# A change to a kernel

A Trainium2 kernel in raw Bass. Each change is traced through the code before it is run; then its result is given, and at the end why.

## The inputs

From the reference program:

~~~python
kernel_name = 'mk_perceiver_d1_seqx_r4_f0b60f'
~~~

The reference program's inputs, by name, type and shape:

~~~text
x: float32 [64, 32, 256]
ctx_768: float32 [64, 257, 192]
L0_xattn_Wq: float32 [256, 256]
L0_xattn_bq: float32 [256]
L0_xattn_Wk: float32 [192, 256]
L0_xattn_bk: float32 [256]
L0_xattn_Wv: float32 [192, 256]
L0_xattn_bv: float32 [256]
L0_xattn_Wo: float32 [256, 256]
L0_xattn_bo: float32 [256]
L0_attn_Wr: float32 [256, 2]
L0_attn_br: float32 [2]
L0_attn_step_bias: float32 [3]
L0_attn_ln1_g: float32 [256]
L0_attn_ln1_b: float32 [256]
L0_attn_ln2_g: float32 [256]
L0_attn_ln2_b: float32 [256]
L0_attn_ls1: float32 [256]
L0_attn_ls2: float32 [256]
L0_attn_Wqkv: float32 [256, 768]
L0_attn_Wout: float32 [256, 256]
L0_attn_Wgate: float32 [256, 256]
L0_attn_Win_ssm: float32 [256, 512]
L0_attn_conv_w: float32 [256, 1, 4]
L0_attn_conv_b: float32 [256]
L0_attn_Wout_ssm: float32 [256, 256]
L0_attn_Wg: float32 [256, 8]
L0_attn_W1: float32 [8, 256, 512]
L0_attn_W2: float32 [8, 512, 256]
L0_attn_W3: float32 [8, 256, 512]
L0_ffn_Wr: float32 [256, 8]
L0_ffn_br: float32 [8]
L0_ffn_W1: float32 [8, 256, 1024]
L0_ffn_b1: float32 [8, 1024]
L0_ffn_W2: float32 [8, 1024, 256]
L0_ffn_b2: float32 [8, 256]
~~~

## The kernel

This version passes the check below. Parts that the changes do not touch are left out, as marked.

~~~python
from contextlib import ExitStack
import numpy as np
import concourse.bass as bass
from concourse import mybir
F32 = mybir.dt.float32
I32 = mybir.dt.int32
U32 = mybir.dt.uint32
F32R = mybir.dt.float32r
ALU = mybir.AluOpType
ACT = mybir.ActivationFunctionType
AXX = mybir.AxisListType.X
P = 128
B, L, D = 64, 32, 256
S, DC = 257, 192
H, HD = 16, 16
N = B * L
T = N // P
SE = S + 1
G = 4
# ... lines 20 to 22 left out
class Mem:
    def __init__(self, nc, st, clear=False):
        self.nc, self.st, self.sems = nc, st, []
        if clear:
            st.callback(self.clear)
    def clear(self):
        self.nc.clear_and_free_semaphores(self.sems)
        self.nc.all_engine_barrier()
    def sb(self, name, shape, dt=F32):
        return self.st.enter_context(self.nc.sbuf_tensor(name, shape, dt))
    def ps(self, name, shape, dt=F32):
        return self.st.enter_context(self.nc.psum_tensor(name, shape, dt))
    def sem(self, name):
        self.sems.append(self.nc.alloc_semaphore(name))
        return self.sems[-1]
class Early:
    def __init__(self, mem, pre):
        self.mem, self.pre, self.loads, self.tensors = mem, pre, [], {}
        self.loaded = mem.sem(pre + "loaded")
# ... lines 42 to 45 left out
        self.total = 16 * len(self.loads)
    def load(self, sp):
        for dst, src in self.loads:
            sp.dma_start(dst, src).then_inc(self.loaded, 16)
# ... lines 50 to 89 left out
def query_phase(nc, io, xs, qs, finite, o, xw, csum, eps, load_early):
    with ExitStack() as st:
        p = Mem(nc, st)
        ident = p.sb("qa_ident", [P, P])
# ... lines 94 to 103 left out
        tp = p.ps("qa_tp", [P, 2, 2, 4 * P])
# ... lines 105 to 120 left out
        def _(sp):
            for c in range(4):
                sp.dma_start(xs[:, 4 * c:4 * c + 4, :],
                             io["x"].rearrange("(t p) d -> p t d", p=P)[:, 4 * c:4 * c + 4, :]).then_inc(x_loaded[c], 16)
                if c == 1:
                    sp.dma_start(ident[:], io["c_ident"]).then_inc(w_loaded, 16)
# ... lines 127 to 132 left out
        def _(pool):
# ... lines 134 to 140 left out
            pool.wait_ge(xw.loaded, xw.total)
# ... lines 142 to 154 left out
        def _(dve):
            HT = T // 2
            def measure(c):
                dve.wait_ge(x_loaded[c], 16)
                for t in range(4 * c, 4 * c + 4):
                    dve.bn_stats(stats[:, t, :], xs[:, t, :]).then_inc(stats_ready, 1)
# ... lines 161 to 185 left out
            def store_turned(c):
                if c >= 2:
                    dve.wait_ge(qp_ready, 2 * c - 2)
                for k in range(2):
                    dve.wait_ge(tp_ready, 2 * c + k + 1)
                    dve.tensor_copy(xnT[:, c % 2, k, :], tp[:, c % 2, k, :]).then_inc(xnT_ready, 1)
# ... lines 192 to 212 left out
        def _(act):
# ... lines 214 to 220 left out
            for c in range(4):
                if c == 1:
                    act.wait_ge(xw.loaded, xw.total)
# ... lines 224 to 227 left out
                if c == 2:
# ... lines 229 to 232 left out
                    for b in range(2):
                        for k in range(2):
                            act.activation(o["cs"][:, b, 0, k, 0:S], o["ctx"][:, 0, k, b, :], ACT.Copy,
                                           accum_out=csum[:, k, b:b + 1]).then_inc(o["ch_ready"], 1)
# ... lines 237 to 264 left out
        return p.sems
def cross_attention_weights(io, m):
# ... lines 267 to 270 left out
    for name, shape in (("bk", [P, 2]), ("c_ident", [P, P]), ("c_istack", [P, L]), ("c_mask4s", [P, 4]),
                        ("c_mask64", [P, 64])):
        w.add(name, shape, (whole, io[name]))
    w.add("c_maskj", [B, 4, D], (whole, io["c_maskj"]))
    w.add("bv", [P, 2], (whole, io["bv"]))
    w.add("bo", [P, D], (whole, io["bo"].partition_broadcast(P)))
# ... lines 277 to 283 stand in the diff
        wk, wv, bk, bo, cl = w["Wk"], w["Wv"], w["bk"], w["bo"], w["ctx_last"]
        ident, istack, mask64, maskj = w["c_ident"], w["c_istack"], w["c_mask64"], w["c_maskj"]
        wks, wvs, ctx, cs, v, qbd = [o[n] for n in ("wks", "wvs", "ctx", "cs", "v", "qbd")]
# ... lines 287 to 289 left out
        mx = p.sb("xa_mx", [P, 2, G])
        nm = p.sb("xa_nm", [P, 2, G])
        pr = p.sb("xa_pr", [P, 2, G, S])
        pT = p.sb("xa_pT", [P, 2, G, 2, P])
        plast = p.sb("xa_plast", [P, 2, G])
        total = p.sb("xa_total", [P, 2, G])
        rinv = p.sb("xa_rinv", [P, 2, G])
        om = p.sb("xa_om", [P, 2, D])
        tl = p.sb("xa_tl", [P, D])
        ol = p.sb("xa_ol", [P, D])
        on = p.sb("xa_on", [P, D])
        kvp = p.ps("xa_kvp", [P, 2, 512])
        sc = p.ps("xa_sc", [P, G, 512])
        ptp = p.ps("xa_ptp", [P, 512])
        ob = p.ps("xa_ob", [P, 512])
        OT = 260
        xs_ready = p.sem("xa_xs_ready")
        eps_set = o["eps_set"]
# ... lines 308 to 316 left out
        kl_ready = p.sem("xa_kl_ready")
# ... lines 318 to 322 left out
        v_ready = p.sem("xa_v_ready")
        q_ready = o["q_ready"]
        s_ready = p.sem("xa_s_ready")
        clip_ready = p.sem("xa_clip_ready")
        mean_ready = p.sem("xa_mean_ready")
        mean_stored = p.sem("xa_mean_stored")
# ... lines 329 to 336 left out
        om_ready = p.sem("xa_om_ready")
        tl_ready = p.sem("xa_tl_ready")
        ol_ready = p.sem("xa_ol_ready")
# ... lines 340 to 345 stand in the diff
                step(b, b % 2, b // 2 % 2)
        def static(b):
            return isinstance(b, int)
        @block.sync
        def _(sp):
            def load_last(b, slot):
                sp.dma_start(vb[:, slot, :], vlx[bass.ds(b, 1), :, :].rearrange("b j d -> (b j) d").unsqueeze(1)
                             .to_broadcast([4, L, D])).then_inc(vb_loaded[slot], 16)
            sp.wait_ge(vl_ready, 1)
            sp.dma_start(vlx, vl[:]).then_inc(vlx_written, 16)
# ... lines 356 to 368 left out
        def _(pe):
            pe.wait_ge(w.loaded, w.total)
            def project_k(b, par, h):
                if h == 0:
                    pe.wait_ge(cr_ready, b + 1)
                    pe.wait_ge(kl_ready, b * 2)
                else:
                    pe.wait_ge(v_ready, b)
# ... lines 377 to 383 left out
            def project_v(b, par):
                pe.wait_ge(kl_ready, b * 2 + 1)
# ... lines 386 to 394 left out
            def scores(b, par):
                pe.wait_ge(q_ready, b * 2 + 2)
                for h in range(2):
                    pe.wait_ge(kl_ready, b * 2 + h + 1)
                    if not (static(b) and b == 0):
                        pe.wait_ge(clip_ready, b * 4 + (2 * h - 2))
                    for n, (a, c) in enumerate(((0, 0), (0, 1), (1, 0))):
                        for j in range(2):
                            rows = slice(64 * j, 64 * j + 64)
# ... lines 404 to 406 left out
            def turn(b, par, h):
                pe.wait_ge(exp_ready, b * 4 + (2 * h + 2))
                pe.wait_ge(pT_ready, b * 2 + h)
                for g in (2 * h, 2 * h + 1):
                    for t in range(2):
                        c = (2 * (g % 2) + t) * P
                        mm = pe.transpose(ptp[:, c:c + P], pr[:, par, g, P * t:P * t + P], ident[:])
                mm.then_inc(ptp_ready, 1)
            def values(b, par, vs, h):
                pe.wait_ge(pT_ready, b * 2 + (h + 1))
                for g in (2 * h, 2 * h + 1):
                    for t in range(2):
                        for j in range(2):
                            mm = pe.matmul(ob[64 * j:64 * j + 64, 33 * g:33 * g + 33], pT[:, par, g, t, 64 * j:64 * j + 64],
                                           v[:, vs, t, g, j, :], start=(g == 0 and t == 0),
                                           stop=(g == G - 1 and t == 1), skip_group_check=True)
                if h == 1:
                    mm.then_inc(o_ready, 1)
            def turn_output(b, par):
                pe.wait_ge(on_ready, b + 1)
                pe.wait_ge(oT_stored, b)
                for h in range(2):
                    for c in (0, 64):
# ... lines 430 to 441 stand in the diff
                    project_k(b + 2, par, 0)
                if not static(b) or b >= 1:
                    turn(b - 1, 1 - par, 1)
# ... lines 445 to 454 left out
            pe.matmul(ptp[0:B, 0:D], cl[:, 0, :], wv[:, 0, :], start=True, stop=False)
            pe.matmul(ptp[0:B, 0:D], cl[0:64, 1, :], wv[0:64, 1, :], start=False, stop=True).then_inc(vlp_ready, 1)
            project_v(0, 0)
# ... lines 458 to 473 stand in the diff
            def queries(b, par):
                if not (static(b) and b < 2):
                    pool.wait_ge(s_ready, b * 2 - 2)
                spread_queries(pool, o, w, qs, b, par)
            def groups(a):
                return a.rearrange("p (g c) -> p g c", g=G)
            def spread(a):
                return a.unsqueeze(2).to_broadcast([P, G, 64])
# ... lines 482 to 501 left out
            def step(b, par, slot):
# ... lines 503 to 513 left out
                if b < 4 or b >= B - 4:
                    c = b if b < 4 else b - B + 8
                    x = xs[:, T // 8 * c:T // 8 * c + T // 8, :]
                    pool.tensor_tensor(x, x, bo[:].unsqueeze(1).to_broadcast([P, T // 8, D]), ALU.add).then_inc(xs_ready, 1)
# ... lines 518 to 524 left out
        def _(act):
            act.wait_ge(w.loaded, w.total)
# ... lines 527 to 532 left out
            def high_context(b, par, slot):
# ... lines 534 to 539 left out
                for k in range(2):
                    act.activation(cs[:, par, 0, k, 0:S], ctx[:, slot, k, par, :], ACT.Copy,
                                   accum_out=csum[:, k, bass.ds(b, 1)]).then_inc(ch_ready, 1)
# ... lines 543 to 547 left out
            def store_v(b, par, vs):
# ... lines 549 to 551 left out
                act.activation(v[:, vs, :, :, :, 0:32].rearrange("p t g j c -> p (t g j) c"),
                               kvp[:, par, :].rearrange("p (n c) -> p n c", c=32), ACT.Copy).then_inc(v_ready, 1)
# ... lines 554 to 570 left out
        def _(dve):
            dve.wait_ge(w.loaded, w.total)
            def rest_k(b, par, h):
                dve.wait_ge(kh_ready, b * 2 + h + 1)
                dve.scalar_tensor_tensor(out=kT[:, par, 1, h, :], in0=kvp[:, (par + h) % 2, 0:SE], scalar=bk[:, h:h + 1],
                                         in1=kT[:, par, 0, h, :], op0=ALU.add, op1=ALU.subtract,
                                         accum_out=finite[:, bass.ds(b * 2 + h, 1)]).then_inc(kl_ready, 1)
            def clip(b, par, h):
# ... lines 579 to 583 left out
                for g in (2 * h, 2 * h + 1):
                    dve.tensor_scalar(pr[:, par, g, :], sc[:, g, 0:S], CLAMP, None, ALU.min, ALU.min,
                                      accum_out=mx[:, par, g:g + 1]).then_inc(clip_ready, 1)
            def bounds(b, par):
                dve.wait_ge(clip_ready, b * 4 + 4)
# ... lines 589 to 591 left out
            def store_probabilities(b, par, h):
                dve.wait_ge(ptp_ready, b * 2 + h + 1)
                dve.tensor_scalar(pT[:, par, 2 * h:2 * h + 2].rearrange("p g t c -> p (g t c)"), ptp[:], 1.0, None,
                                  ALU.min).then_inc(pT_ready, 1)
            def mask_output(b, par):
                dve.wait_ge(o_ready, b + 1)
                o = ob[:, 0:G * 33].rearrange("p (g c) -> p g c", g=G)
                dve.wait_ge(plast_ready, b + 1)
                if not (static(b) and b < 2):
                    dve.wait_ge(on_ready, b - 1)
                dve.tensor_tensor(total[:, par, :], o[:, :, 32], plast[:, par, :], ALU.add).then_inc(total_ready, 1)
                dve.tensor_tensor(om[:, par, :].rearrange("p (g j c) -> p g j c", g=G, j=2),
                                  o[:, :, 0:32].unsqueeze(2).to_broadcast([P, G, 2, 32]),
                                  mask64[:].rearrange("p (j c) -> p j c", j=2).unsqueeze(1).to_broadcast([P, G, 2, 32]),
                                  ALU.mult).then_inc(om_ready, 1)
            def invert(b, par):
                dve.wait_ge(total_ready, b + 1)
                if not (static(b) and b < 2):
                    dve.wait_ge(on_ready, b - 1)
                dve.reciprocal(rinv[:, par, :], total[:, par, :]).then_inc(rinv_ready, 1)
            def store_output(b):
                dve.wait_ge(oTp_ready, b + 1)
                if not (static(b) and b == B - 1):
                    dve.wait_ge(o_ready, b + 2)
                dve.tensor_tensor(oT[:, :, bass.ds(b * L, L)], ob[:, OT:OT + 2 * L].rearrange("p (h q) -> p h q", h=2),
                                  w["bv"][:].unsqueeze(2).to_broadcast([P, 2, L]), ALU.add).then_inc(oT_stored, 1)
            def step(b, par, slot):
# ... lines 619 to 623 left out
                if not static(b) or b >= 3:
                    store_output(b - 3)
                if not static(b) or b < B - 1:
                    rest_k(b + 1, 1 - par, 1)
                if not static(b) or b >= 1:
                    store_probabilities(b - 1, 1 - par, 0)
                bounds(b, par)
                if not static(b) or b >= 1:
                    store_probabilities(b - 1, 1 - par, 1)
# ... lines 633 to 635 left out
            rest_k(0, 0, 1)
            dve.wait_ge(vlp_ready, 1)
            dve.tensor_tensor(vl[:], ptp[0:B, 0:D].unsqueeze(1).to_broadcast([B, 4, D]), maskj[:],
# ... lines 639 to 658 stand in the diff
        "c_ident": np.eye(P, dtype=np.float32),
        "c_istack": (p[:, None] % L == np.arange(L)).astype(np.float32),
        "c_mask4s": -SCALE * (p[:, None] % 64 // HD == np.arange(4)).astype(np.float32),
        "c_mask64": (p[:, None] // L == np.arange(64) // HD).astype(np.float32),
        "c_mask4": (p[:, None] % 64 // HD == np.arange(4)).astype(np.float32),
        "c_onesr": np.ones((1, P), np.float32),
        "c_route": np.concatenate([
            (p[:, None] < p) - 1.0, np.ones((P, P)), np.tile(p % T != 0, (P, 1)), np.tile(np.arange(E), (P, 1)),
# ... lines 667 to 669 left out
        "one2": np.ones((P, 2), np.float32),
# ... lines 671 to 677 left out
class Link:
    def __init__(self, eng, sem, base=0):
        self.eng, self.sem, self.base, self.n = eng, sem, base, 0
    def __call__(self, ins):
        self.n += 1
        ins.then_inc(self.sem, 1)
        self.eng.wait_ge(self.sem, self.base + self.n)
# ... lines 685 to 687 left out
    link(dve.scalar_tensor_tensor(out=tmp, in0=tmp, scalar=-0.5, in1=ve, op0=ALU.mult, op1=ALU.mult))
    link(dve.scalar_tensor_tensor(out=rs, in0=tmp, scalar=1.5, in1=rs, op0=ALU.add, op1=ALU.mult))
def merge_weights(io, m):
    w = Early(m, "mw_")
    for name in ("g1", "b1"):
        w.add(name, [P, 2], (whole, io[name]))
# ... lines 694 to 706 stand in the diff
        ve = p.sb("mg_ve", [P, 2, T])
        rt = p.sb("mg_rt", [P, 2, T])
        rs = p.sb("mg_rs", [P, 2, T])
# ... lines 710 to 723 stand in the diff
        sqrt_ready = p.sem("mg_sqrt_ready")
        shift_ready = p.sem("mg_shift_ready")
        hd_ready = p.sem("mg_hd_ready")
        ha_ready = p.sem("mg_ha_ready")
        tp_ready = p.sem("mg_tp_ready")
        nT_stored = p.sem("mg_nT_stored")
        step = p.sem("mg_step")
# ... lines 731 to 737 stand in the diff
            return (0, 1, 2, 3) if i < 2 else (2, 3)
        def by_dve(i):
            return () if i < 2 else (0, 1)
        @block.sync
        def _(sp):
            for i in range(NG):
                sp.wait_ge(x1_ready, 2 * i + 2)
                sp.dma_start(base[:, GT * i:GT * i + GT, :], xs[:, GT * i:GT * i + GT, :]).then_inc(base_written[i], 16)
                if i == 0:
                    load_early(sp)
        @block.gpsimd
        def _(pool):
            for i in range(NG):
                pool.wait_ge(base_written[i], 16)
                if i == 0:
                    pool.wait_ge(xa_ready, XA)
                pool.wait_ge(xd_ready, GT * i + GT - XA)
                pool.dma_start(base[:, GT * i:GT * i + GT, :], xin[:, GT * i:GT * i + GT, :], accum_op=ALU.add
                               ).then_inc(base_added, 16)
        @block.tensor
        def _(pe):
# ... lines 759 to 771 stand in the diff
                pe.wait_ge(hd_ready, sum(len(by_dve(g)) for g in range(i + 1)))
                if i >= 2:
# ... lines 774 to 784 stand in the diff
        @block.vector
# ... lines 786 to 804 stand in the diff
                dve.wait_ge(x1_ready, s + 1)
                for t in (2 * s, 2 * s + 1):
                    dve.bn_stats(stats[:, t, :], xs[:, t, :]).then_inc(step, 1)
                    link.n += 1
            def scales(h):
# ... lines 810 to 818 left out
                refine(dve, link, ve[:, :, g], rt[:, :, g], rs[:, :, g], tmp[:, :, g])
                dve.scalar_tensor_tensor(out=shift[:, :, g], in0=mv[:, g, 0].unsqueeze(1).to_broadcast([P, 2, HT]), scalar=-1.0,
                                         in1=rs[:, :, g], op0=ALU.mult, op1=ALU.mult).then_inc(shift_ready, 1)
# ... lines 822 to 835 stand in the diff
                if s == 4:
                    scales(0)
            measure(NS2 - 1)
            scales(1)
            for i in (2, 3):
                for j in by_dve(i):
                    normalise(xh, 1, GT * i + j, hd_ready)
            for t in range(XA, T):
                normalise(xin, 0, t, xd_ready)
        @block.scalar
        def _(act):
# ... lines 847 to 850 left out
            def normalise(dst, a, t, ready):
                act.activation(dst[:, t, :], xs[:, t, :], ACT.Identity, bias=shift[:, a, t:t + 1],
                               scale=rs[:, a, t:t + 1]).then_inc(ready, 1)
# ... lines 854 to 860 stand in the diff
            root(0)
            act.wait_ge(shift_ready, 1)
            for i in (0, 1):
                for j in by_act(i):
                    normalise(xh, 1, GT * i + j, ha_ready)
            for t in range(XA):
                normalise(xin, 0, t, xa_ready)
# ... lines 868 to 870 left out
            for i in (2, 3):
                for j in by_act(i):
                    normalise(xh, 1, GT * i + j, ha_ready)
            for i in (1, 2, 3):
                store_turned(i)
        return p.sems
# ... lines 877 to 889 left out
def state_space_phase(nc, w, nT, xb_, sg, r_all, base_added, load_early, rc, aw, o, alpha, ws):
    with ExitStack() as st:
# ... lines 892 to 902 left out
        xb = p.ps("ss_xb", [P, 2, V2])
# ... lines 904 to 934 left out
        def _(pe):
            pe.wait_ge(w.loaded, w.total)
# ... lines 937 to 966 left out
        def _(pool):
            def step(s, par):
# ... lines 969 to 976 left out
                if s == 5:
                    pool.wait_ge(aw.loaded, aw.total)
# ... lines 979 to 981 left out
            pool.wait_ge(w.loaded, w.total)
            pool.tensor_tensor(wos[:], wos[:], ls1[:].unsqueeze(1).to_broadcast([P, 2, D]), ALU.mult).then_inc(wosl_ready, 1)
            steps(pool, step)
        @block.scalar
        def _(act):
            act.wait_ge(w.loaded, w.total)
            def step(s, par):
                act.wait_ge(x_ready, s + 1)
                act.wait_ge(conv, s * 8)
                act.activation(xp[:, :, :, 3:], xb[:].rearrange("p h (b q) -> p h b q", q=L), ACT.Copy).then_inc(x_stored, 1)
# ... lines 992 to 1003 left out
            act.wait_ge(rc.loaded, rc.total)
            for i in range(2):
                act.activation(halt[:, i, :], r_all[:, :, 1], ACT.Sigmoid,
                               bias=rc["step_bias"][:, i:i + 1]).then_inc(halt_ready, 1)
            act.activation(alpha[:], r_all[:, :, 0], ACT.Sigmoid).then_inc(alpha_ready, 1)
        @block.vector
        def _(dve):
            dve.wait_ge(w.loaded, w.total)
            dve.wait_ge(pad_ready, 1)
            def output(s, par):
                if isinstance(s, int) and s == 0:
                    dve.wait_ge(base_added, 16 * NG)
# ... lines 1016 to 1052 left out
        return p.sems
# ... lines 1054 to 1059 left out
    w.tensors.update(c_ident=rc["ident"], ls1=mw["ls1"])
# ... lines 1061 to 1063 left out
def self_attention_phase(nc, w, nT, sg, alpha, xb, stats, idle, ws, base, base_added, retired):
    with ExitStack() as st:
        p = Mem(nc, st, clear=True)
        p.sems += retired
        ident, mask4 = w["c_ident"], w["c_mask4"]
        wqk, wv, wout = w["Wqk2"], w["Wv2"], w["Wout2"]
# ... lines 1070 to 1077 left out
        oT = p.sb("sa_oT", [P, 2, P])
# ... lines 1079 to 1097 left out
        def placed(j, par):
            rows = slice(L * j, L * j + L)
# ... lines 1100 to 1102 left out
        def _(pe):
            pe.wait_ge(w.loaded, w.total)
            def step(t, par):
# ... lines 1106 to 1123 left out
                if there(t, 0):
                    for h in range(2):
                        for b in range(4):
                            for r in range(2):
                                rows = slice(64 * r, 64 * r + 64)
# ... lines 1129 to 1131 left out
                if there(t, -1):
# ... lines 1133 to 1142 left out
                    mm.then_inc(v_ready, 1)
                if there(t, 2):
                    pe.wait_ge(oT_stored, t - 1)
# ... lines 1146 to 1150 left out
                if there(t, 1):
# ... lines 1152 to 1154 left out
                    if there(t, 2):
                        pe.wait_ge(oT_stored, t - 1)
# ... lines 1157 to 1165 left out
        def _(pool):
            pool.wait_ge(w.loaded, w.total)
            for a in range(2):
                pool.memset(vbd[:, a], 0.0).then_inc(vbd_zeroed, 1)
            def step(t, par):
# ... lines 1171 to 1189 left out
                if isinstance(t, int) and t == T - 1:
                    pool.wait_ge(sg_ready, T - GT)
                    for i in range(NG - 1):
                        add_share(pool, base, sg, i).then_inc(base_added, 16)
            tiles(pool, step)
        @block.scalar
        def _(act):
# ... lines 1197 to 1206 left out
            def step(t, par):
                if there(t, 0):
                    act.wait_ge(v_ready, t + 1)
# ... lines 1210 to 1230 left out
        def _(dve):
            dve.wait_ge(w.loaded, w.total)
            def measure(c):
                dve.wait_ge(xb_ready, c + 1)
                dve.bn_stats(stats[:, bass.ds(c, 1), :].rearrange("p t c -> p (t c)"),
                             xb[:, bass.ds(c, 1), :].rearrange("p t c -> p (t c)")).then_inc(stats_ready, 1)
            dve.wait_ge(vbd_zeroed, 2)
            def step(t, par):
                if there(t, 0):
                    dve.wait_ge(s_ready, t + 1)
                    scores = sb_[:, :, 0:256].rearrange("p r (h k) -> p r h k", k=L)
                    dve.tensor_reduce(mx[:].rearrange("p (r h) -> p r h", r=2), scores, AXX, ALU.max).then_inc(mx_ready, 1)
# ... lines 1243 to 1248 left out
                if there(t, 0):
                    dve.wait_ge(exp_ready, t + 1)
                    dve.tensor_reduce(sm[:], es[:], AXX, ALU.add).then_inc(sm_ready, 1)
# ... lines 1252 to 1261 left out
                if there(t, 1):
# ... lines 1263 to 1265 left out
                    dve.tensor_copy(oT[:], otb[:, 0:2, :]).then_inc(oT_stored, 1)
                if there(t, -1):
                    dve.wait_ge(v_ready, t + 2)
# ... lines 1269 to 1274 left out
E = 8
# ... lines 1276 to 1318 left out
NG, GT = 4, T // 4
# ... lines 1320 to 1329 left out
def normalise_rows(act, xh, x, shift, rs, tiles, ready):
    for t in tiles:
        act.activation(xh[:, t, 0:D], x[:, t, :], ACT.Identity, bias=shift[:, t:t + 1], scale=rs[:, t:t + 1]).then_inc(ready, 1)
# ... lines 1333 to 1335 left out
def first_router_phase(nc, io, rc, eps, x, stats, rows, xh, lg, share, base, base_added, rs, shift, xd_ready, xa_ready, rows_written,
                       top, sel, sel_ready):
    with ExitStack() as st:
        p = Mem(nc, st)
        ident, gb, iota, ones, wg = rc["ident"], rc["gb"], rc["iota"], rc["ones"], rc["Wg"]
# ... lines 1341 to 1351 left out
        tp = p.ps("n_tp", [P, 2, 2, GT * P])
# ... lines 1353 to 1473 left out
def route_phase(nc, pre, rc, top, sel, sel_ready, weight, te, source, target, place_of, lg, capped, load, opening, early_work, scalar_work, gather,
                weight_ready=None, first=None):
    J, M2 = J2 if capped else J1, 2 * T
    with ExitStack() as st:
        p = Mem(nc, st)
        def sb(name, shape, dt=F32):
            return p.sb(pre + name, shape, dt)
        prefix, ones, reset, start, limit = [rc[n] for n in ("prefix", "ones", "reset", "first", "limit")]
# ... lines 1482 to 1493 left out
        copy_f, idle = sb("copy_f", [P, J]), sb("idle", [P, J])
# ... lines 1495 to 1639 left out
    return {"w13": w13, "w2": w2, **at, "x": m.sb("e1_x", [P, 2, D]),
            "x_loaded": [m.sem(f"e1_x_loaded{i}") for i in range(2)], "w1h_ready": m.sem("e1_w1h_ready"),
            "w3h_ready": m.sem("e1_w3h_ready"), "w3l_ready": m.sem("e1_w3l_ready")}
# ... lines 1643 to 1654 left out
def first_experts_phase(nc, rc, rows, base, shares, source, target, place_of, te, b, weight, lg, ws):
    with ExitStack() as st:
        p = Mem(nc, st)
        w13, w2, w1h, w3h, w13l = b["w13"], b["w2"], b["w1h"], b["w3h"], b["w13l"]
        x, x_loaded, w1h_ready, w3l_ready = b["x"], b["x_loaded"], b["w1h_ready"], b["w3l_ready"]
        w2s = p.sb("e1_w2s", [P, 2, 2, 4, D], F32R)
        ident, gb, ls2 = rc["ident"], rc["gb"], rc["ls2"]
# ... lines 1662 to 1879 left out
def second_router_phase(nc, io, rc, eps, base, x2, xh, xb, rs, shift, xh_ready, top, sel, sel_ready):
    with ExitStack() as st:
        p = Mem(nc, st)
        ident, iota, ones, raw, br = rc["ident"], rc["iota"], rc["ones"], rc["F_Wr"], rc["F_br"]
# ... lines 1884 to 1895 left out
        tp = p.ps("cr_tp", [P, 2, 2, GT * P])
# ... lines 1897 to 1913 left out
        def _(sp):
            for i in range(NG):
                sp.dma_start(x2[:, GT * i:GT * i + GT, :],
                             base[0:N, :].rearrange("(p t) d -> p t d", p=P)[:, GT * i:GT * i + GT, :]).then_inc(x2_loaded[i], 16)
# ... lines 1918 to 1921 left out
        def _(act):
# ... lines 1923 to 1928 left out
            def store_turned(i):
                if i >= 2:
                    act.wait_ge(lp_ready, i - 1)
                for k in range(2):
                    act.wait_ge(tp_ready, 2 * i + k + 1)
                    act.activation(xT[:, i % 2, k, :], tp[:, i % 2, k, :], ACT.Copy).then_inc(xT_ready, 1)
# ... lines 1935 to 1953 left out
        def _(pe):
# ... lines 1955 to 1971 left out
            def turn_logits(i):
                pe.wait_ge(lgT_ready, i + 1)
                pe.transpose(lq[:, i // 2, P * (i % 2):P * (i % 2) + P], lgT[:, i, :], ident[:]).then_inc(lq_ready, 1)
            pe.wait_ge(rc.loaded, rc.total)
# ... lines 1976 to 1993 left out
        def _(dve):
            link = Link(dve, step)
            dve.wait_ge(rc.loaded, rc.total)
# ... lines 1997 to 2055 left out
def second_experts_phase(nc, io, rc, rows, x2, source, target, first, b):
# ... lines 2057 to 2063 left out
    ident, b1 = rc["ident"], rc["F_b1"]
    with ExitStack() as st:
# ... lines 2066 to 2104 left out
        def _(sp):
            def load(e, par):
                sp.dma_start(b2[:, par, :], io["F_b2"][bass.ds(e, 1), :].partition_broadcast(P).rearrange("p a d -> p (a d)")).then_inc(b_loaded[par], 16)
# ... lines 2108 to 2173 left out
        def _(act):
# ... lines 2175 to 2193 left out
            def step(e, par):
                for f in range(M):
# ... lines 2196 to 2200 left out
                    act.activation(h[:, f % HB, :], hb[:, f % HB, :], ACT.Gelu,
                                   bias=b1[:, bass.ds(e, 1), f:f + 1].rearrange("p a b -> p (a b)")).then_inc(h_ready, 1)
# ... lines 2203 to 2212 left out
        def _(pool):
            def gather(e, par):
                for s in range(ST):
                    i = e * ST + s
                    gather_rows(pool, x[:, par, s, :], rows, source[:, i:i + 1]).then_inc(x_loaded[par], 16)
# ... lines 2218 to 2307 left out
def build_program(nc, io):
    with ExitStack() as st:
# ... lines 2310 to 2313 left out
        vlx = nc.dram_tensor("vlx", (B, 4, D), F32, kind="Internal").ap()
        base = nc.dram_tensor("base", (N + P, D), F32, kind="Internal").ap()
        w_loaded = m.sem("w_loaded")
        rows2_written = m.sem("rows2_written")
        base_written = [m.sem(f"base_written{i}") for i in range(NG)]
        base_added = m.sem("base_added")
# ... lines 2320 to 2331 left out
        xs = xs_oT[:, 0:T * D].rearrange("p (t d) -> p t d", d=D)
        oT = xs_oT[:, T * D:2 * T * D].rearrange("p (k n) -> p k n", k=2)
        xh2 = xs_oT[:, T * D:].rearrange("p (t d) -> p t d", d=D + 2)
        rc = routing_constants(io, m)
        top = m.sb("top", [P, T, 8])
        sel = m.sb("sel", [P, 3, T, E])
        sel_ready = [m.sem(f"sel_ready{i}") for i in range(2)]
        with ExitStack() as s0:
            m0 = Mem(nc, s0)
# ... lines 2341 to 2346 stand in the diff
                qs = m1.sb("qs", [P, 2, 2, N], F32R)
                xw = cross_attention_weights(io, m1)
# ... lines 2349 to 2355 stand in the diff
            xb = nT_xb[:, 1, :].rearrange("p (t d) -> p t d", d=D)
            at_w13 = next_place(nc)
            w13 = m0.sb("w13", [P, E * 4, F1])
            w2 = m0.sb("w2", [P, E * 4, D])
            def load_experts(sp):
                for e in range(E):
                    for c, name in enumerate(("W1", "W3")):
                        sp.dma_start(w13[:, 4 * e + 2 * c:4 * e + 2 * c + 2, :],
# ... lines 2364 to 2366 left out
            sg = oT[:].rearrange("p k (t c) -> p (k t) c", c=D)
            with ExitStack() as s2:
                m2 = Mem(nc, s2)
                aw = self_attention_weights(io, m2, rc, mw)
# ... lines 2371 to 2377 stand in the diff
                self_attention_phase(nc, aw, nT, sg, alpha, xb, stats, xs, ws, base, base_added, retired)
            source1, target1 = m0.sb("source1", [P, J1], I32), m0.sb("target1", [P, J1], I32)
            place1 = m0.sb("place1", [P, J1], I32)
            e1 = first_experts_buffers(m0, w13, w2, (at_xs_oT, at_nT_xb, at_w13))
# ... lines 2382 to 2389 left out
            rs1, shift1 = m0.sb("rs1", [P, T]), m0.sb("shift1", [P, T])
            xd_ready, xa_ready = m0.sem("n_xd_ready"), m0.sem("n_xa_ready")
            rows1_written = [m0.sem(f"rows1_written{i}") for i in range(NG)]
            xh1 = xs
            def last_rows(act):
                normalise_rows(act, xh1, xb, shift1, rs1, range(2 * GT, T), xa_ready)
            def write_last_rows(sp):
                for i in (2, 3):
                    sp.wait_ge(xa_ready, GT * i)
# ... lines 2399 to 2413 left out
        def write_second_rows(sp):
            load_second_experts(sp, io, e2["w"], e2["w_loaded"], 0, 0)
            sp.wait_ge(weight2_ready, 1)
            for i in range(NG):
                sp.wait_ge(xh2_ready, GT * i + GT)
                sp.dma_start(rows2.rearrange("(p t) d -> p t d", p=P)[:, GT * i:GT * i + GT, :],
                             xh2[:, GT * i:GT * i + GT, :]).then_inc(rows2_written, 16)
# ... lines 2421 to 2455 left out
    io = {}
# ... lines 2457 to 2459 left out
        io[name] = nc.dram_tensor("in_" + name, v.shape, mybir.dt.from_np(v.dtype), kind="ExternalInput").ap()
# ... lines 2461 to 2464 left out
~~~

## The check

Each version is built for the chip and then run in the instruction-level simulator with its race detector on. The run must end, and the outputs must be finite and agree with the reference within bounds. A version can fail by a data race, a semaphore race, a deadlock, NaN or inf, wrong values, a read of memory that it has not written, or a refusal by the build. The simulator fills memory that was never written with NaN and refuses most reads of bytes that still belong to an earlier tile.

## Change 1, to the kernel above

~~~diff
--- before.py
+++ after.py
@@ -277,7 +277,22 @@
     w.add("ctx_last", [P, 2, B], (lambda t: t[:, 0, :], io["ctx_last"][0:P, :]),
           (lambda t: t[0:64, 1, :], io["ctx_last"][P:DC, :]))
     return w
-def cross_attention_phase(nc, io, w, xs, qs, oT, finite, csum, mean, vlx, o, load_late, retired):
+def guard_values(dve, oT, bad, mean, c, guarded):
+    n = CUT[c + 1] - CUT[c]
+    for h in range(2):
+        dve.copy_predicated(oT[:, h, P * CUT[c]:P * CUT[c + 1]].rearrange("p (b q) -> p b q", q=L),
+                            bad[:].unsqueeze(2).to_broadcast([P, 4 * n, L]),
+                            mean[:, h, 4 * CUT[c]:4 * CUT[c + 1]].unsqueeze(2).to_broadcast([P, 4 * n, L])
+                            ).then_inc(guarded, 1)
+def project_pair(pe, out, oT, wo, s):
+    for t in range(2):
+        for k in range(2):
+            mm = pe.matmul(out[:, t, :], oT[:, k, P * (2 * s + t):P * (2 * s + t) + P], wo[:, k, :],
+                           start=(k == 0), stop=(k == 1))
+    return mm
+CUT = (0, 2, 4, 8, 12, 16)
+EARLY_PAIRS = 2
+def cross_attention_phase(nc, io, w, xs, qs, oT, finite, csum, mean, vlx, o, load_late, retired, mw, rc, same, ok, bad):
     with ExitStack() as st:
         p = Mem(nc, st, clear=True)
         p.sems += retired
@@ -340,6 +355,11 @@
         on_ready = p.sem("xa_on_ready")
         oTp_ready = p.sem("xa_oTp_ready")
         oT_stored = p.sem("xa_oT_stored")
+        same_ready = p.sem("xa_same_ready")
+        ok_ready = p.sem("xa_ok_ready")
+        okb_ready = p.sem("xa_okb_ready")
+        bad_ready = p.sem("xa_bad_ready")
+        guarded = p.sem("xa_guarded")
         block = st.enter_context(nc.Block(no_gpsimd_drain=True))
         def run_steps(eng, step, first, last):
             for b in range(first, last):
@@ -430,12 +450,22 @@
                         mm = pe.matmul(ob[c:c + 64, OT + L * h:OT + L * h + L], on[:, P * h + c:P * h + c + 64], istack[:],
                                        start=True, stop=True, skip_group_check=True)
                 mm.then_inc(oTp_ready, 1)
+            def mean_values():
+                pe.wait_ge(v_ready, B)
+                pe.wait_ge(kl_ready, B * 2)
+                for h in range(2):
+                    for k, rows in ((0, P), (1, 64)):
+                        mm = pe.matmul(kvp[:, h, 0:B], wv[0:rows, k, P * h:P * h + P], csum[0:rows, k, :],
+                                       start=(k == 0), stop=(k == 1))
+                mm.then_inc(mean_ready, 1)
             def step(b, par, slot):
                 scores(b, par)
                 if not static(b) or b < B - 1:
                     project_k(b + 1, 1 - par, 1)
                 if not static(b) or b >= 1:
                     turn(b - 1, 1 - par, 0)
+                if b == B - 1:
+                    mean_values()
                 if not static(b) or b < B - 1:
                     project_v(b + 1, 1 - par)
                 if not static(b) or b < B - 2:
@@ -458,16 +488,20 @@
             project_k(1, 1, 0)
             run_steps(pe, step, 0, B)
             turn(B - 1, 1, 0)
+            pe.wait_ge(rc.loaded, rc.total)
+            pe.wait_ge(clip_ready, B * 4)
+            pe.wait_ge(ok_ready, 1)
+            pe.matmul(sc[:, 3, 0:1], rc["ones"], ok[:], start=True, stop=True).then_inc(okb_ready, 1)
             turn(B - 1, 1, 1)
             turn_output(B - 2, 0)
             values(B - 1, 1, 3, 0)
             values(B - 1, 1, 3, 1)
-            for h in range(2):
-                for k, rows in ((0, P), (1, 64)):
-                    mm = pe.matmul(kvp[:, h, 0:B], wv[0:rows, k, P * h:P * h + P], csum[0:rows, k, :],
-                                   start=(k == 0), stop=(k == 1))
-            mm.then_inc(mean_ready, 1)
+            pe.wait_ge(mw.loaded, mw.total)
+            pe.wait_ge(guarded, 2)
+            project_pair(pe, sc[:, 0, :].rearrange("p (t d) -> p t d", t=2), oT, mw["Wo"], 0)
             turn_output(B - 1, 1)
+            pe.wait_ge(guarded, 4)
+            project_pair(pe, sc[:, 1, :].rearrange("p (t d) -> p t d", t=2), oT, mw["Wo"], 1)
         @block.gpsimd
         def _(pool):
             pool.wait_ge(w.loaded, w.total)
@@ -639,20 +673,32 @@
                               ALU.mult).then_inc(vl_ready, 1)
             rest_k(1, 1, 0)
             run_steps(dve, step, 0, B)
+            dve.wait_ge(kl_ready, B * 2)
+            dve.tensor_tensor(same[:], finite[:], finite[:], ALU.is_equal).then_inc(same_ready, 1)
+            dve.wait_ge(same_ready, 1)
+            dve.tensor_reduce(ok[:], same[:], AXX, ALU.min).then_inc(ok_ready, 1)
             mask_output(B - 2, 0)
             invert(B - 2, 0)
             store_output(B - 3)
             store_probabilities(B - 1, 1, 0)
-            store_probabilities(B - 1, 1, 1)
-            mask_output(B - 1, 1)
-            invert(B - 1, 1)
-            store_output(B - 2)
+            dve.wait_ge(okb_ready, 1)
+            dve.tensor_scalar(bad[:], sc[:, 3, 0:1], float(P), None, ALU.is_lt).then_inc(bad_ready, 1)
             dve.wait_ge(mean_ready, 1)
             dve.scalar_tensor_tensor(out=mean[:], in0=kvp[:, :, 0:B], scalar=1.0 / S,
                                      in1=w["bv"][:].unsqueeze(2).to_broadcast([P, 2, B]), op0=ALU.mult, op1=ALU.add
                                      ).then_inc(mean_stored, 1)
+            store_probabilities(B - 1, 1, 1)
+            dve.wait_ge(bad_ready, 1)
+            dve.wait_ge(mean_stored, 1)
+            dve.wait_ge(oT_stored, 16)
+            guard_values(dve, oT, bad, mean, 0, guarded)
+            mask_output(B - 1, 1)
+            invert(B - 1, 1)
+            store_output(B - 2)
+            guard_values(dve, oT, bad, mean, 1, guarded)
             store_output(B - 1)
-            dve.wait_ge(mean_stored, 1)
+            dve.wait_ge(guarded, 4)
+            dve.wait_ge(oT_stored, B)
 def constants():
     p = np.arange(P)
     return {
@@ -694,13 +740,10 @@
     w.add("ls1", [P, D], (whole, io["ls1"].partition_broadcast(P)))
     w.add("Wo", [P, 2, D], (whole, by_rows(io["Wo"])))
     return w
-def merge_phase(nc, w, rc, oT, finite, mean, xs, xin, nT, idle, base, base_written, base_added, load_early):
+def merge_phase(nc, w, rc, oT, bad, mean, xs, xin, nT, idle, base, base_written, base_added, load_early):
     with ExitStack() as st:
         p = Mem(nc, st)
-        wo, g1, b1, ident, ones = w["Wo"], w["g1"], w["b1"], rc["ident"], rc["ones"]
-        same = p.sb("mg_same", [P, 2 * B + 8])
-        ok = p.sb("mg_ok", [P, 1])
-        bad = p.sb("mg_bad", [P, 1], U32)
+        wo, g1, b1, ident = w["Wo"], w["g1"], w["b1"], rc["ident"]
         first = p.sb("mg_first", [P, 1])
         stats = p.sb("mg_stats", [P, T, 6])
         mv = p.sb("mg_mv", [P, T, 2])
@@ -710,14 +753,13 @@
         tmp = p.sb("mg_tmp", [P, 2, T])
         shift = p.sb("mg_shift", [P, 2, T])
         xh = idle.rearrange("p a (b d) -> p (a b) d", d=D)
-        fp = p.ps("mg_fp", [P, 512])
+        tp0 = p.ps("mg_tp0", [P, 2, GT * P])
         xo = p.ps("mg_xo", [P, 3, 2, D])
-        tp = p.ps("mg_tp", [P, 2, 2, GT * P])
+        tp1 = p.ps("mg_tp1", [P, 2, GT * P])
+        tp = (tp0, tp1)
         xd_ready = p.sem("mg_xd_ready")
         xa_ready = p.sem("mg_xa_ready")
         guarded = p.sem("mg_guarded")
-        ok_ready = p.sem("mg_ok_ready")
-        okb_ready = p.sem("mg_okb_ready")
         xo_ready = p.sem("mg_xo_ready")
         x1_ready = p.sem("mg_x1_ready")
         var_ready = p.sem("mg_var_ready")
@@ -731,7 +773,6 @@
         block = st.enter_context(nc.Block(no_gpsimd_drain=True))
         NS2 = T // 2
         XA = 3
-        CUT = (0, 2, 4, 8, 12, 16)
         def chunks_before(t):
             return sum(c <= t for c in CUT[:-1])
         def by_act(i):
@@ -759,13 +800,10 @@
             pe.wait_ge(w.loaded, w.total)
             pe.wait_ge(rc.loaded, rc.total)
             def project(s):
-                pe.wait_ge(guarded, 2 * chunks_before(2 * s + 1))
+                pe.wait_ge(guarded, 2 * (chunks_before(2 * s + 1) - EARLY_PAIRS))
                 if s >= 3:
                     pe.wait_ge(x1_ready, s - 2)
-                for t in range(2):
-                    for k in range(2):
-                        mm = pe.matmul(xo[:, s % 3, t, :], oT[:, k, P * (2 * s + t):P * (2 * s + t) + P], wo[:, k, :],
-                                       start=(k == 0), stop=(k == 1))
+                mm = project_pair(pe, xo[:, s % 3], oT, wo, s)
                 mm.then_inc(xo_ready, 1)
             def turn(i):
                 pe.wait_ge(ha_ready, sum(len(by_act(g)) for g in range(i + 1)))
@@ -774,11 +812,9 @@
                     pe.wait_ge(nT_stored, 2 * i - 2)
                 for k in range(2):
                     for j in range(GT):
-                        mm = pe.transpose(tp[:, i % 2, k, P * j:P * j + P], xh[:, GT * i + j, P * k:P * k + P], ident[:])
+                        mm = pe.transpose(tp[i % 2][:, k, P * j:P * j + P], xh[:, GT * i + j, P * k:P * k + P], ident[:])
                     mm.then_inc(tp_ready, 1)
-            pe.wait_ge(ok_ready, 1)
-            pe.matmul(fp[:, 0:1], ones, ok[:], start=True, stop=True).then_inc(okb_ready, 1)
-            for s in range(NS2):
+            for s in range(EARLY_PAIRS, NS2):
                 project(s)
             for i in range(NG):
                 turn(i)
@@ -786,19 +822,9 @@
         def _(dve):
             link = Link(dve, step)
             dve.wait_ge(w.loaded, w.total)
-            link(dve.tensor_tensor(same[:], finite[:], finite[:], ALU.is_equal))
-            dve.tensor_reduce(ok[:], same[:], AXX, ALU.min).then_inc(ok_ready, 1)
-            dve.wait_ge(okb_ready, 1)
-            link(dve.tensor_scalar(bad[:], fp[:, 0:1], float(P), None, ALU.is_lt))
-            def guard(c):
-                n = CUT[c + 1] - CUT[c]
-                for h in range(2):
-                    dve.copy_predicated(oT[:, h, P * CUT[c]:P * CUT[c + 1]].rearrange("p (b q) -> p b q", q=L),
-                                        bad[:].unsqueeze(2).to_broadcast([P, 4 * n, L]),
-                                        mean[:, h, 4 * CUT[c]:4 * CUT[c + 1]].unsqueeze(2).to_broadcast([P, 4 * n, L])
-                                        ).then_inc(guarded, 1)
             def add(s):
-                dve.wait_ge(xo_ready, s + 1)
+                if s >= EARLY_PAIRS:
+                    dve.wait_ge(xo_ready, s + 1 - EARLY_PAIRS)
                 x1 = xs[:, 2 * s:2 * s + 2, :]
                 dve.tensor_tensor(x1, xo[:, s % 3], x1, ALU.add).then_inc(x1_ready, 1)
             def measure(s):
@@ -822,14 +848,12 @@
             def normalise(dst, a, t, ready):
                 dve.tensor_scalar(dst[:, t, :], xs[:, t, :], mv[:, t, 0:1], rs[:, a, t:t + 1],
                                   ALU.subtract, ALU.mult).then_inc(ready, 1)
-            guard(0)
-            guard(1)
-            guard(2)
+            guard_values(dve, oT, bad, mean, 2, guarded)
             add(0)
-            guard(3)
             add(1)
+            guard_values(dve, oT, bad, mean, 3, guarded)
             measure(0)
-            guard(4)
+            guard_values(dve, oT, bad, mean, 4, guarded)
             for s in range(2, NS2):
                 add(s)
                 measure(s - 1)
@@ -854,7 +878,7 @@
             def store_turned(i):
                 for k in range(2):
                     act.wait_ge(tp_ready, 2 * i + k + 1)
-                    act.activation(nT[:, k, GT * P * i:GT * P * i + GT * P], tp[:, i % 2, k, :], ACT.Identity,
+                    act.activation(nT[:, k, GT * P * i:GT * P * i + GT * P], tp[i % 2][:, k, :], ACT.Identity,
                                    bias=b1[:, k:k + 1], scale=g1[:, k:k + 1]).then_inc(nT_stored, 1)
             act.wait_ge(w.loaded, w.total)
             act.activation(first[:], g1[:, 0:1], ACT.Sqrt)
@@ -2341,6 +2365,8 @@
             finite = m0.sb("finite", [P, 2 * B + 8])
             csum = m0.sb("csum", [P, 2, B])
             mean = m0.sb("mean", [P, 2, B])
+            same = m0.sb("same", [P, 2 * B + 8])
+            ok, bad = m0.sb("ok", [P, 1]), m0.sb("bad", [P, 1], U32)
             mw = merge_weights(io, m0)
             with ExitStack() as s1:
                 m1 = Mem(nc, s1)
@@ -2349,7 +2375,8 @@
                 mo = Mem(nc, s1)
                 opening = cross_attention_opening(mo)
                 retired = query_phase(nc, io, xs, qs, finite, opening, xw, csum, eps, xw.load)
-                cross_attention_phase(nc, io, xw, xs, qs, oT, finite, csum, mean, vlx, opening, lambda sp: (mw.load(sp), rc.load(sp)), retired + mo.sems)
+                cross_attention_phase(nc, io, xw, xs, qs, oT, finite, csum, mean, vlx, opening, lambda sp: (mw.load(sp), rc.load(sp)), retired + mo.sems,
+                                      mw, rc, same, ok, bad)
             at_nT_xb = next_place(nc)
             nT_xb = m0.sb("nT_xb", [P, 2, T * D])
             nT = nT_xb[:, 0, :].rearrange("p (k n) -> p k n", k=2)
@@ -2371,7 +2398,7 @@
                 ao = self_attention_opening(m2)
                 with ExitStack() as s3:
                     sw = state_space_weights(io, Mem(nc, s3), mw)
-                    retired = merge_phase(nc, mw, rc, oT, finite, mean, xs, xb, nT, w13[:, 0:T // 2, :], base[0:N, :].rearrange("(p t) d -> p t d", p=P),
+                    retired = merge_phase(nc, mw, rc, oT, bad, mean, xs, xb, nT, w13[:, 0:T // 2, :], base[0:N, :].rearrange("(p t) d -> p t d", p=P),
                                           base_written, base_added, sw.load)
                     retired += state_space_phase(nc, sw, nT, xb, sg, r_all, base_added, lambda sp: (aw.load(sp), load_experts(sp)),
                                                  rc, aw, ao, alpha, ws)
~~~

### Trace

1. The hunks, in order.
- Module level: `guard_values`, `project_pair`, `CUT` and `EARLY_PAIRS = 2` are added; the signature of `cross_attention_phase` gains `mw, rc, same, ok, bad`.
- Five semaphores: `xa_same_ready`, `xa_ok_ready`, `xa_okb_ready`, `xa_bad_ready`, `xa_guarded`.
- PE: `mean_values` (writes `kvp`) moves into step B-1.
- PE tail: the ones matmul goes into `sc[:, 3, 0:1]`; two pairs are projected into `sc[:, 0]` and `sc[:, 1]`.
- DVE tail: `same`, `ok`, `bad`, an earlier `mean`, and guards 0 and 1 on `oT`.
- Merge tensors: `same`, `ok`, `bad` leave; PSUM becomes `tp0`, `xo`, `tp1`; `ok_ready` and `okb_ready` leave.
- Merge PE, DVE and ACT: projection starts at s=2, counts shift by 2, `tp[i % 2][:, k, ...]` is indexed.
- Builder: `same`, `ok`, `bad` go into `m0`; both calls are updated.

2. Can `mean_values` block PE at b=63? It waits `v_ready >= 64` and `kl_ready >= 128`. `scores(63)` has already waited `kl_ready` 63*2+1+1=128. An ordinary step b runs `project_k(b + 1, 1 - par, 1)` right after `scores(b)`, and that waits `v_ready >= b+1`. At b=63 the same pattern would be 64. The new wait stands even later, after `turn(62, 1, 0)`. `project_v(63)` was issued in step 62. The ACT step's order is left out, but the ordinary pattern already requires that `store_v(b)` needs nothing from PE beyond `scores(b)`. No cycle.

3. Is `kvp` free then? `v_ready` 64 closes the reads by `store_v`. `kl_ready` 128 closes `rest_k`, which itself waited `kh_ready`. `project_v(b + 1)` is skipped at b=63 and `project_k(b + 2)` too, so nothing overwrites the result. `csum` column 63 comes from `high_context(63)`; PE waited `cr_ready >= 64` in `project_k(63, 1, 0)`. The Pool line joining `ch_ready` to `cr_ready` is left out; the dependency of the context remainder on `cs` makes it the natural chain.

4. The ones matmul: does it overwrite scores still being read? `pe.wait_ge(clip_ready, B * 4)` is 256, four increments per b. The wait in `scores`, `clip_ready, b * 4 + (2 * h - 2)`, shows clip is the releasing reader of `sc`. `ok_ready` comes from DVE just after its loop. `rc["ones"]` is covered by `rc.loaded`. The SP place of `load_late` is left out; `rc` and `mw` live in outer pools, so their bytes are not shared with this phase.

5. DVE tail against PE tail, by hand. DVE: `ok_ready`; `mask_output(62)` on `o_ready` 63, from `values(62)` in PE step 63; `store_output(61)`; `store_probabilities(63, 1, 0)` on `ptp_ready` 127. PE's `turn(63, 1, 0)` precedes its `ok_ready` wait, and gives 127. PE then gives `okb_ready`, and waits `pT_ready` 127 in `turn(63, 1, 1)`, which DVE gives before its `okb_ready` wait. DVE then does `bad`, `mean`, `store_probabilities(63, 1, 1)` on `ptp_ready` 128. PE's `turn_output(62)` needs `on_ready` 63 and `oT_stored` 62, both reached. `values(63)` gives `o_ready` 64. PE waits `guarded` 2: guard 0 needs `oT_stored` 16 only. DVE's `mask_output(63)` needs `o_ready` 64, already given before that PE wait. `store_output(62)` gives 63, PE's `turn_output(63)` follows, guard 1 gives `guarded` 4, `store_output(63)` needs `oTp_ready` 64, issued before PE's `guarded` 4 wait. The chain runs through.

6. Same-engine reads on DVE. The Trainium skill's VectorE page says that the drain does not make a read-after-write safe. `same` to `ok` has `dve.wait_ge(same_ready, 1)`; `bad` and `mean` have their waits before guard 0; `oT_stored` 16 covers batches 0 to 15, which is exactly columns 0 to 511 of guards 0 and 1 (32 per batch). `finite` columns from the loop are covered by `kl_ready` 128.

7. Bank conflicts in the tail. `ob`: `turn_output(62)` waits for `on_ready` 63, after `mask_output(62)`; `store_output(62)` waits `o_ready` 64. The early projections touch banks of `sc[:, 0]` and `sc[:, 1]`, which DVE no longer reads; `bad` reads `sc[:, 3]`, after `okb_ready`. Closed. Within `project_pair`, t=0 finishes both k before t=1 starts, so the second start's clearing of the bank's bits harms no open sum; the PSUM page gives exactly that rule.

8. Does the sum reach merge under the right address? Cross attention holds `kvp` 2 banks, `sc` 4, `ptp` 1, `ob` 1: all 8. So nothing outside occupies PSUM there. Old merge held 1+3+4=8, so again nothing outside. New merge: `tp0` is 2*512*4=4096 bytes, banks 0-1; `xo` 3*2*256*4=6144 bytes, banks 2-4; `tp1` banks 5-6. With allocation in order, `xo[:, 0]` is `sc[:, 0]` (bank 2), `xo[:, 1]` is `sc[:, 1]` (bank 3); element t*256+d agrees. Those bytes are written, under another name. Nothing in the printed lines refills them between the phases.

9. What orders `add(0)` after the last `project_pair`? Its matmuls carry no increment and `add` skips the wait for s<2. Between stand the Block's end and `clear`, whose `self.nc.all_engine_barrier()` follows. The block asks only `no_gpsimd_drain=True`, leaving PE's drain in place. The Trainium skill's PSUM page says drain waits for the engine to go fully idle. The program also carries `nT` from ACT in merge to PE in the state-space phase with no semaphore passed in its signature, so this phase boundary already bears a cross-engine handover. It closes on the barrier, with some remainder about its unseen inside.

10. Merge counts. `project(2)`: `chunks_before(5)`=3, `guarded` 2, guard 2 (tiles 4-7). s=4: `chunks_before(9)`=4, 4. s=6 and 7: 5, 6. Guard 2, 3, 4 give 2, 4, 6. s=3 reuses `xo[:, 0]` and waits `x1_ready` 1, given by `add(0)`. s=7 waits 5, `add(4)`. `add(2)` waits `xo_ready` 1, `add(7)` waits 6; six projections give 6. `measure(0)` waits `x1_ready` 1. Correct.

11. Removed DVE lines: the two `link(...)` calls raised `step` and `link.n` together, so both counts drop alike. Merge's guard 2 writes `oT` to batch 31 and reads `bad` and `mean`; the final `dve.wait_ge(oT_stored, B)` and earlier waits cover them.

12. Space: `same` 544 bytes plus two 4-byte columns move outward; growth is small and the total cannot be formed. PSUM falls to 7 banks. Five semaphores are added and freed by `clear`. `CUT` is global now, so `chunks_before` still resolves; `mw` exists before the call.

13. No fault was found. The riskiest access is the unsemaphored read of `xo[:, 0]` and `xo[:, 1]` across phases; the order is given by the drained Block end and `all_engine_barrier`, the address by the split of `tp`. The forecast is a pass.

Verdict before the run: it passes the check (chance of passing: 82 in 100).

### Result

The version read memory that it had not written, or went out of bounds.

~~~text
RuntimeError: Attempt to read data for psum tensor mg_xo (id: 8) accessed memory that's potentially conflicting with
  - xa_sc (line 34, 
~~~

## Trying a fix

The message, cut after "line 34,", refuses a read of PSUM tensor mg_xo because its bytes may still belong to xa_sc. The last `project_pair` calls write `sc[:, 0, :]` and `sc[:, 1, :]`; the phase then closes xa_sc. `merge_phase` allocates mg_xo by `p.ps("mg_xo", ...)`, and its PE writes start at `EARLY_PAIRS`, so `add(0)` reads `xo[:, 0]`, which nothing wrote under that name. Matching banks pass on no ownership: splitting `tp` into `tp0` and `tp1` is what set this off. A repair can use one tensor that is alive from the early projections to the last `add`. It must be allocated after `query_phase` and freed before `state_space_phase`, whose banks it would otherwise hold. Holding xa_sc costs four banks; `tp0` and `tp1` take the other four. No other printed merge PSUM tensor is read before merge writes it.

~~~diff
--- before.py
+++ after.py
@@ -293,5 +293,5 @@
 CUT = (0, 2, 4, 8, 12, 16)
 EARLY_PAIRS = 2
-def cross_attention_phase(nc, io, w, xs, qs, oT, finite, csum, mean, vlx, o, load_late, retired, mw, rc, same, ok, bad):
+def cross_attention_phase(nc, io, w, xs, qs, oT, finite, csum, mean, vlx, o, load_late, retired, mw, rc, same, ok, bad, sc):
     with ExitStack() as st:
         p = Mem(nc, st, clear=True)
@@ -315,5 +315,4 @@
         on = p.sb("xa_on", [P, D])
         kvp = p.ps("xa_kvp", [P, 2, 512])
-        sc = p.ps("xa_sc", [P, G, 512])
         ptp = p.ps("xa_ptp", [P, 512])
         ob = p.ps("xa_ob", [P, 512])
@@ -741,5 +740,5 @@
     w.add("Wo", [P, 2, D], (whole, by_rows(io["Wo"])))
     return w
-def merge_phase(nc, w, rc, oT, bad, mean, xs, xin, nT, idle, base, base_written, base_added, load_early):
+def merge_phase(nc, w, rc, oT, bad, mean, xs, xin, nT, idle, base, base_written, base_added, load_early, sc):
     with ExitStack() as st:
         p = Mem(nc, st)
@@ -755,5 +754,5 @@
         xh = idle.rearrange("p a (b d) -> p (a b) d", d=D)
         tp0 = p.ps("mg_tp0", [P, 2, GT * P])
-        xo = p.ps("mg_xo", [P, 3, 2, D])
+        xo = [sc[:, a, :].rearrange("p (t d) -> p t d", t=2) for a in range(3)]
         tp1 = p.ps("mg_tp1", [P, 2, GT * P])
         tp = (tp0, tp1)
@@ -804,5 +803,5 @@
                 if s >= 3:
                     pe.wait_ge(x1_ready, s - 2)
-                mm = project_pair(pe, xo[:, s % 3], oT, wo, s)
+                mm = project_pair(pe, xo[s % 3], oT, wo, s)
                 mm.then_inc(xo_ready, 1)
             def turn(i):
@@ -827,5 +826,5 @@
                     dve.wait_ge(xo_ready, s + 1 - EARLY_PAIRS)
                 x1 = xs[:, 2 * s:2 * s + 2, :]
-                dve.tensor_tensor(x1, xo[:, s % 3], x1, ALU.add).then_inc(x1_ready, 1)
+                dve.tensor_tensor(x1, xo[s % 3], x1, ALU.add).then_inc(x1_ready, 1)
             def measure(s):
                 dve.wait_ge(x1_ready, s + 1)
@@ -2376,6 +2375,8 @@
                 opening = cross_attention_opening(mo)
                 retired = query_phase(nc, io, xs, qs, finite, opening, xw, csum, eps, xw.load)
+                held = ExitStack()
+                sc = Mem(nc, held).ps("xa_sc", [P, G, 512])
                 cross_attention_phase(nc, io, xw, xs, qs, oT, finite, csum, mean, vlx, opening, lambda sp: (mw.load(sp), rc.load(sp)), retired + mo.sems,
-                                      mw, rc, same, ok, bad)
+                                      mw, rc, same, ok, bad, sc)
             at_nT_xb = next_place(nc)
             nT_xb = m0.sb("nT_xb", [P, 2, T * D])
@@ -2400,5 +2401,6 @@
                     sw = state_space_weights(io, Mem(nc, s3), mw)
                     retired = merge_phase(nc, mw, rc, oT, bad, mean, xs, xb, nT, w13[:, 0:T // 2, :], base[0:N, :].rearrange("(p t) d -> p t d", p=P),
-                                          base_written, base_added, sw.load)
+                                          base_written, base_added, sw.load, sc)
+                    held.close()
                     retired += state_space_phase(nc, sw, nT, xb, sg, r_all, base_added, lambda sp: (aw.load(sp), load_experts(sp)),
                                                  rc, aw, ao, alpha, ws)
~~~

`add(0)` and `add(1)` now read the tensor that the early pairs wrote, so no bytes change owner between the phases. PSUM totals are 4+2+1+1 banks in cross attention and 4+2+2 in merge, exactly eight each. The tensor is allocated and closed in stack order within PSUM. Remaining risks are an allocator that demands one order over SBUF and PSUM together, and the unsemaphored handover, which rests on the Block's end and the barrier. Both look small. Chance of passing: 83 in 100.

The patched version passed the check.

The pass confirms that one live tensor, `xa_sc`, ends the refusal, and that the Block's end and the barrier suffice for this check; it was not run on a chip. The patch ends the refusal and keeps the early projections. It makes the early pairs and `add` name one tensor that stays allocated. If banks 2 and 3 already served both names, the engines do the same work as before, and what changes is that the handover no longer rests on where the allocator places two tensors. Merge now reserves eight banks, one of them unused. The cause says that splitting `tp` "is what set this off"; the fault came from projecting two pairs into `sc` while merge's loop begins at `EARLY_PAIRS`. The try's "no bytes change owner between the phases" holds only for `xa_sc`: with all eight banks in use in both phases, `tp0` and `tp1` take the banks of `kvp`, `ptp` and `ob`, which is harmless because merge writes them before it reads them.

## Why change 1 failed

The rule comes from the check's statement: most reads of bytes that still belong to an earlier tensor are refused.

Before the change, merge projected every pair itself, over `range(NS2)`, into its own `xo`, and `add(s)` waited for `xo_ready`. Each slot was therefore written as `mg_xo` before it was read.

On a chip the PSUM bytes would persist, so values would be right if bank 2 really served both `sc[:, 0]` and `xo[:, 0]`. The message shows an overlap, but not its offset, and the allocator is not printed. No chip run was made, so harm stays unclear.

The trace in hindsight. Step 8 went wrong. It found the place, computed `xo[:, 0]` on bank 2 and `xo[:, 1]` on bank 3, and wrote "Those bytes are written, under another name." It then closed on equal addresses and on nothing refilling the banks, as if the checker followed addresses rather than tensors. The diff of change 1 and the printed kernel show two allocations in separate stacks. Listing the writers of `mg_xo` before `add(0)` would have given none for slots 0 and 1.

Step 13 repeated the error by saying that the address is settled by the split of `tp`. Step 9's order argument answers a different question: the barrier can order the accesses without making the bytes belong to `mg_xo`. The patched version passes with no semaphore added there. Its side remark about `nT` lends little, because that handover crosses the boundary after merge, whose `Mem(nc, st)` sets no `clear`, and not the boundary between cross attention and merge.

The semaphore counts of steps 5 and 10 hold: `guarded` 2, 4, 6, six `xo_ready` increments, and `ok_ready` and `okb_ready` before their readers. Step 12's total of 7 banks holds for the failing version's merge phase. Step 2 has a slip that changes no wait: at b=63 `par` is 1, so `turn(b - 1, 1 - par, 0)` is `turn(62, 0, 0)`, not `turn(62, 1, 0)`.

To carry over. When a change moves a producer into an earlier phase, check that producer and consumer use one tensor that is still allocated at the read. Matching addresses in two separately allocated tensors does not satisfy this check.
